# A change to a kernel

A Trainium2 kernel in raw Bass. Each change is traced through the code before it is run; then its result is given, and at the end why.

## The inputs

The reference program's inputs, by name, type and shape:

~~~text
L0_attn_x: float32 [8, 512, 128]
L0_attn_Wd_q_w: float32 [128, 64]
L0_attn_Wd_q_b: float32 [64]
L0_attn_Wu_q_w: float32 [64, 128]
L0_attn_Wu_q_b: float32 [128]
L0_attn_Wq_r_w: float32 [64, 128]
L0_attn_Wq_r_b: float32 [128]
L0_attn_Wk_r_w: float32 [128, 128]
L0_attn_Wk_r_b: float32 [128]
L0_attn_Wd_kv_w: float32 [128, 64]
L0_attn_Wd_kv_b: float32 [64]
L0_attn_Wu_k_w: float32 [64, 128]
L0_attn_Wu_k_b: float32 [128]
L0_attn_Wu_v_w: float32 [64, 128]
L0_attn_Wu_v_b: float32 [128]
L0_attn_Wo_w: float32 [128, 128]
L0_attn_Wo_b: float32 [128]
L0_ffn_W_r: float32 [128, 128]
L0_ffn_W_k: float32 [128, 128]
L0_ffn_W_v: float32 [128, 128]
L0_ffn_mu_r: float32 [128]
L0_ffn_mu_k: float32 [128]
~~~

## The kernel

This version passes the check below. Parts that the changes do not touch are left out, as marked.

~~~python
from contextlib import ExitStack
import concourse.bass as bass
import numpy as np
from concourse import mybir
F32 = mybir.dt.float32
BF16 = mybir.dt.bfloat16
ACT = mybir.ActivationFunctionType
ALU = mybir.AluOpType
AX_X = mybir.AxisListType.X
P = 128
B, S, D = 8, 512, 128
H = 16
HD = D // H
DL = 64
T = S // P
UNITS = 4
# ... lines 17 to 23 stand in the diff
ROWS = 96
MAX_AT = ROWS
VW = 32
EPS = 1e-5
# ... lines 28 to 41 stand in the diff
        def sb(name, shape, dt=F32):
            return ctx.enter_context(nc.sbuf_tensor(name, shape, dt))
        def psum(name, shape, dt=F32):
# ... lines 45 to 54 stand in the diff
        x_in = [sb(f"x_in{i}", [P, T, D]) for i in range(2)]
        stats = sb("stats", [P, T, 6])
        mean_var = sb("mean_var", [P, T, 2])
        var_eps = sb("var_eps", [P, T])
# ... lines 59 to 65 stand in the diff
        full = {n: sb(f"{n}_full", [P, S]) for n in "qk"}
        rest = {n: sb(f"{n}_rest", [P, S]) for n in "qk"}
        parts = {n: sb(f"{n}_parts", [P, 3, S], BF16) for n in "qk"}
        q_stack = [sb(f"q_stack{i}", [P, H, S], BF16) for i in range(2)]
        k_stack = [sb(f"k_stack{i}", [P, H, S], BF16) for i in range(2)]
        vals = [sb(f"vals{i}", [P, T, H, VW]) for i in range(2)]
# ... lines 72 to 76 left out
        zeros = sb("zeros", [P, HPU * T])
# ... lines 78 to 83 left out
        attnT = sb("attnT", [P, S])
        mix_a = {n: sb(f"mix_a_{n}", [P, S]) for n in "rk"}
        mix_b = {n: sb(f"mix_b_{n}", [P, S]) for n in "rk"}
        mixed = {n: sb(f"mixed_{n}", [P, S]) for n in "rk"}
        gate = sb("gate", [P, T, D])
        relu = sb("relu", [P, S])
        relu_sq = sb("relu_sq", [P, S])
        gated = sb("gated", [P, T, D])
        x_bias = sb("x_bias", [P, T, D])
        base = [sb(f"base{i}", [P, T, D]) for i in range(2)]
        y = sb("y", [P, T, D])
        ps_max = [psum(f"ps_max{i}", [P, 2, S]) for i in range(2)]
        ps_exp = [psum(f"ps_exp{g}", [P, S]) for g in range(2)]
        ps_pv = psum("ps_pv", [P, S])
# ... lines 98 to 110 stand in the diff
        pv_spill = nc.dram_tensor("pv_spill", (UNITS, HPU, VW, S), F32, kind="Internal").ap()
        rden_spill = nc.dram_tensor("rden_spill", (H, S), F32, kind="Internal").ap()
        ident_in = sem("ident_in")
        consts_in = sem("consts_in")
        fills = sem("fills")
# ... lines 116 to 121 stand in the diff
        mv_ready = sem("mv_ready")
# ... lines 123 to 132 stand in the diff
        part1_ready = {n: sem(f"{n}_part1_ready") for n in "qk"}
        part2_ready = {n: sem(f"{n}_part2_ready") for n in "qk"}
        spilled = {n: sem(f"{n}_spilled") for n in "qk"}
        stacked = {n: sem(f"{n}_stacked") for n in "qk"}
        mix_half = sem("mix_half")
        mixed_ready = {n: sem(f"mixed_{n}_ready") for n in "rk"}
        relu_sq_ready = sem("relu_sq_ready")
# ... lines 140 to 148 left out
        pv_done = sem("pv_done")
# ... lines 150 to 155 left out
        attn_ready = sem("attn_ready")
# ... lines 157 to 173 left out
        def ended(b):
            return isinstance(b, int) and b == B
        def first(b):
            return isinstance(b, int) and b == 0
# ... lines 178 to 180 left out
        def _(sp):
            def value(count):
                if not isinstance(count, int):
                    sp.compute_val(count)
# ... lines 185 to 190 stand in the diff
                if not (isinstance(n, int) and n == 0):
                    sp.wait_ge(stacked[name], copies_read)
                for part in range(3):
                    sp.dma_start(spills[name][part].rearrange("d h q -> h d q"),
                                 parts[name][:, part, :]).then_inc(spilled[name], DMA)
            def stack(name, n, par):
                scores_read = value(SPB * (n - 1))
                sp.wait_ge(spilled[name], 3 * DMA * (n + 1))
                if not (isinstance(n, int) and n < 2):
                    sp.wait_ge(scores_ready[1], scores_read)
                dst = (q_stack if name == "q" else k_stack)[par]
                at = 0
                for q_part, count in RUNS:
                    if name == "q":
                        src = spills[name][q_part:q_part + 1].to_broadcast([count, HD, H, S])
                    else:
                        src = spills[name][0:count]
                    sp.dma_start(dst[at:at + HD * count, :, :], src).then_inc(stacked[name], DMA)
                    at += HD * count
# ... lines 210 to 231 left out
            def spread_inverse(b):
# ... lines 233 to 237 left out
                sp.dma_start(rden[:, :], src).then_inc(rden_spread, DMA)
            def store(b):
                sp.wait_ge(taken["out"], b + 1)
                sp.dma_start(out_view[b], y[:, :, :]).then_inc(stored, DMA)
            def body(b, par):
                for o, c, cpar, s in steps(b, par):
                    more = not last(b)
                    if o == 0 and more:
                        load_x(b + 1, 1 - par)
                    if o % STEPS == 3 and softmax_begun(c) and s >= STEPS:
                        spill_pv(c, s // STEPS - 1)
# ... lines 249 to 278 stand in the diff
                stack(name, 0, 0)
            batches(sp, body)
            spill_pv(B - 1, UNITS - 1)
            gather(B - 1)
            spread_inverse(B - 1)
            store(B - 1)
            sp.wait_ge(stored, DMA * B)
        CONSTS = 6 * DMA
# ... lines 287 to 364 stand in the diff
                    pe.wait_ge(stacked["q"], STACKS * DMA * (b + 1))
                if not (first(b) and r < 2):
                    pe.wait_ge(row_max, SPB * b + r - 1)
                for g in range(2):
                    head, qt = 2 * (r // T) + g, r % T
                    last_mm = mm(ps_max[r % 2][:, g, :], q_stack[par][0:ROWS, head, qt * P:(qt + 1) * P],
                                 k_stack[par][0:ROWS, head, :], start=True, stop=True)
                last_mm.then_inc(raw_scores, 1)
            def scores_for_exp(b, par, s, g):
                u, kt, pp = s // STEPS, s % STEPS // 2, s % 2
                if s % STEPS == 0 and g == 0:
                    pe.wait_ge(max_stacked[u % 2], DMA * (UNITS // 2 * b + u // 2 + 1))
# ... lines 377 to 381 left out
            def probs_values(b, par, u, kt):
# ... lines 383 to 385 left out
                for j in range(HPU):
                    last_mm = mm(ps_pv[VW * j:VW * (j + 1), :], vals[par][:, kt, HPU * u + j, :],
# ... lines 388 to 395 left out
            def body(b, par):
                n, more = b + 1, not last(b)
                for o, c, cpar, s in steps(b, par):
# ... lines 399 to 403 left out
                    if softmax_begun(c):
# ... lines 405 to 408 left out
                        elif s % STEPS == 1 and s > 1:
                            probs_values(c, cpar, u - 1, T - 1)
                        elif s == 1 and not first(c):
                            probs_values(c - 1, 1 - cpar, UNITS - 1, T - 1)
# ... lines 413 to 492 stand in the diff
                    act.wait_ge(stacked[name], STACKS * DMA * n)
                activation(parts[name][:, 0, :], full[name][:, :], ACT.Copy).then_inc(part0_ready[name], 1)
            def part1(name, n):
                act.wait_ge(rest_ready[name], n + 1)
                activation(parts[name][:, 1, :], rest[name][:, :], ACT.Copy).then_inc(part1_ready[name], 1)
            def take_max(b, u):
                act.wait_ge(ready["max"], UNITS * b + u + 1)
                if not (first(b) and u < 2):
                    act.wait_ge(max_stacked[u % 2], DMA * (UNITS // 2 * b + u // 2))
                activation(max_rows[u % 2][:, :], ps_misc_bf[0:COLS_MAX, 0:P], ACT.Copy).then_inc(taken["max"], 1)
            def take_ffn_r(n):
                act.wait_ge(ready["ffn_r"], n + 1)
                if not (isinstance(n, int) and n == 0):
                    act.wait_ge(taken["ffn_v"], n)
                activation(gate[:, :, :], tok("ffn_r", n), ACT.Tanh, scale=0.5).then_inc(taken["ffn_r"], 1)
# ... lines 508 to 512 left out
            def softmax_exp(b, s):
                for g in range(2):
                    act.wait_ge(scores_ready[g], SPB * b + s + 1)
                    if g == 0 and not (first(b) and s < STEPS):
                        act.wait_ge(pv_done, T * (UNITS * b + s // STEPS - 1) + s % STEPS // 2 + 1)
                    activation(probs[:, s % STEPS, g, :], ps_exp[g][:, :], ACT.Exp,
                               scale=SCALE).then_inc(probs_ready[g], 1)
            def take_pv(b, u):
                act.wait_ge(pv_done, T * (UNITS * b + u + 1))
                if not (first(b) and u < 2):
                    act.wait_ge(pv_spilled[u % 2], DMA * (UNITS // 2 * b + u // 2))
                activation(pv[u % 2][:, :], ps_pv[:, :], ACT.Copy).then_inc(pv_taken, 1)
# ... lines 525 to 531 stand in the diff
                        if s % STEPS == 2 and s > 2:
                            take_pv(c, s // STEPS - 1)
                        elif s == 2 and not first(c):
                            take_pv(c - 1, UNITS - 1)
# ... lines 536 to 562 stand in the diff
            batches(act, body)
            take_pv(B - 1, UNITS - 1)
        @block.vector
        def _(dve):
            vec = nc.vector
            def layer_norm_stats(n, par):
                dve.wait_ge(x_landed, DMA * (n + 1))
                for t in range(T):
                    last_op = vec.bn_stats(stats[:, t, :], x_in[par][:, t, :])
                last_op.then_inc(stats_ready, 1)
            def mean_variance(n):
                for t in range(T):
                    last_op = vec.bn_aggr(mean_var[:, t, :], stats[:, t, :])
                last_op.then_inc(mv_ready, 1)
                dve.wait_ge(mv_ready, n + 1)
                vec.tensor_scalar(var_eps[:, :], mean_var[:, :, 1], EPS, None, ALU.add).then_inc(var_ready, 1)
            def layer_norm(n, par):
                dve.wait_ge(rstd_ready, n + 1)
                if not (isinstance(n, int) and n == 0):
                    dve.wait_ge(ready["xT"], n)
                for t in range(T):
# ... lines 584 to 616 stand in the diff
                if not (isinstance(n, int) and n == 0):
                    dve.wait_ge(base_ready, n)
                vec.scalar_tensor_tensor(gated[:, :, :], gate[:, :, :], 1.0, tok("ffn_v", n),
                                         ALU.add, ALU.mult).then_inc(taken["ffn_v"], 1)
            def invert(b):
                dve.wait_ge(pv_gathered, 2 * DMA * (b + 1))
                if not first(b):
                    dve.wait_ge(rden_spilled, DMA * b)
                vec.reciprocal(rden_c[:, :], den[:, :]).then_inc(rden_ready, 1)
            def normalise(b):
                dve.wait_ge(rden_spread, DMA * (b + 1))
# ... lines 628 to 636 left out
            def reduce_rows(b, r):
# ... lines 638 to 642 left out
                dst = neg_max[unit % 2][:, :].rearrange("p (h t) -> p h t", t=T)
# ... lines 644 to 651 left out
            def body(b, par):
                n, more = b + 1, not last(b)
                for o, c, cpar, s in steps(b, par):
                    if more and o == 1:
                        dve.wait_ge(stats_ready, n + 1)
                    ahead(c, s)
                    if not first(b) and not ended(b):
                        if o == 15:
# ... lines 660 to 666 stand in the diff
                            layer_norm_stats(n, 1 - par)
                        if o == 1:
# ... lines 669 to 688 stand in the diff
            vec.memset(xT[:, 0:1], 0.0).then_inc(fills, 1)
            layer_norm_stats(0, 0)
            dve.wait_ge(stats_ready, 1)
            mean_variance(0)
# ... lines 693 to 713 stand in the diff
            normalise(B - 1)
            finish(B - 1, 1)
        @block.gpsimd
        def _(pool):
            gp = nc.gpsimd
# ... lines 719 to 726 stand in the diff
                                 ALU.add).then_inc(rot_ready[name], 1)
            def rest_after_part0(name, n):
                pool.wait_ge(part0_ready[name], n + 1)
                gp.tensor_tensor(rest[name][:, :], full[name][:, :], parts[name][:, 0, :],
# ... lines 731 to 735 left out
            def split_max(unit, u):
                pool.wait_ge(row_max, STEPS * (unit + 1))
# ... lines 738 to 751 left out
            def mix(name, n):
                mu, omu = (MU_R, OMU_R) if name == "r" else (MU_K, OMU_K)
                gp.tensor_scalar(mix_a[name][:, :], xT[:, 1:1 + S], cols[:, mu:mu + 1], 0.0,
                                 ALU.mult, ALU.add)
                gp.tensor_scalar(mix_b[name][:, :], xT[:, 0:S], cols[:, omu:omu + 1], 0.0,
                                 ALU.mult, ALU.add).then_inc(mix_half, 1)
                pool.wait_ge(mix_half, 2 * n + (1 if name == "r" else 2))
                if not (isinstance(n, int) and n == 0):
                    pool.wait_ge(ready[f"ffn_{name}"], n)
                gp.tensor_tensor(mixed[name][:, :], mix_a[name][:, :], mix_b[name][:, :],
                                 ALU.add).then_inc(mixed_ready[name], 1)
            def square(n):
                pool.wait_ge(taken["ffn_k"], n + 1)
                if not (isinstance(n, int) and n == 0):
                    pool.wait_ge(ready["ffn_v"], n)
# ... lines 767 to 773 stand in the diff
                pool.wait_ge(x_bias_ready, n + 1)
                if not (isinstance(n, int) and n < 2):
                    pool.wait_ge(taken["out"], n - 1)
                gp.tensor_tensor(base[par][:, :, :], x_bias[:, :, :], gated[:, :, :],
                                 ALU.add).then_inc(base_ready, 1)
# ... lines 779 to 807 stand in the diff
            def clear_stacks(par):
                gp.memset(q_stack[par][:, :, :].bitcast(F32), 0.0)
                gp.memset(k_stack[par][:, :, :].bitcast(F32), 0.0).then_inc(cleared, 1)
                pool.wait_ge(cleared, 2 * par + 2)
                gp.memset(k_stack[par][MAX_AT:P, :, :].bitcast(F32), TWO_ONES).then_inc(cleared, 1)
                pool.wait_ge(cleared, 2 * par + 3)
            gp.memset(max_cols[:, :], 0.0)
            gp.memset(zeros[:, :], 0.0).then_inc(cleared, 1)
# ... lines 816 to 831 stand in the diff
            batches(pool, body)
def kernel(**inputs):
    import ml_dtypes
# ... lines 835 to 860 stand in the diff
    sign = np.where(np.arange(D) % 2 == 0, -1.0, 1.0).astype(np.float32)[:, None]
# ... lines 862 to 868 stand in the diff
    args = [nc.dram_tensor(k, v.shape, mybir.dt.from_np(v.dtype), kind="ExternalInput").ap()
            for k, v in arrays.items()]
    out = nc.dram_tensor("out_dram", (B, S, D), F32, kind="ExternalOutput").ap()
    build(nc, *args, out)
    r = run_bass_kernel_spmd(nc, [arrays], core_ids=[0])
    return r.results[0]["out_dram"]
~~~

## The check

Each version is built for the chip and then run in the instruction-level simulator with its race detector on. The run must end, and the outputs must be finite and agree with the reference within bounds. A version can fail by a data race, a semaphore race, a deadlock, NaN or inf, wrong values, a read of memory that it has not written, or a refusal by the build. The simulator fills memory that was never written with NaN and refuses most reads of bytes that still belong to an earlier tile.

## Change 1, to the kernel above

~~~diff
--- before.py
+++ after.py
@@ -17,7 +17,7 @@
 HPU = H // UNITS
 STEPS = 8
 SPB = UNITS * STEPS
-LEAD = 12
+LEAD = 14
 RUNS = ((0, 3), (1, 2), (2, 1))
 PRODUCTS = sum(n for _, n in RUNS)
 USED = PRODUCTS * HD
@@ -28,14 +28,15 @@
 SCALE = 1.0 / float(H + DL + DL) ** 0.5
 TWO_ONES = float(np.array([0x3F803F80], np.uint32).view(np.float32)[0])
 DMA = 16
-DOWN, KROPE, KROPE_ROT, OUT, FFN_R, FFN_K, FFN_V, IDENT = range(8)
-UP, QROPE, QROPE_ROT = range(3)
+DOWN_T, KROPE, OUT, FFN_R, FFN_K, FFN_V, IDENT = range(7)
+UP, QROPE = range(2)
 UP_V = 1
-B_DOWN, B_UQ, B_QR, B_QR_ROT, B_UK, B_KR, B_KR_ROT, MU_R, MU_K, OMU_R, OMU_K = range(11)
+F_Q, F_QROPE, F_K, F_V = range(4)
+B_DOWN, B_KR, B_UQ, B_QR, B_UK, B_UV, MU_R, MU_K, OMU_R, OMU_K = range(10)
 STACKS = len(RUNS)
 DCH = S * H // P
 COLS_MAX = 3 * HPU * T
-def build(nc, x, w_sq_dram, w_lat_dram, cols_dram, rows_dram, trig_dram, ident_dram, out):
+def build(nc, x, w_sq_dram, w_lat_dram, cols_dram, row_o_dram, trig_dram, ident_dram, out):
     x_view = x.rearrange("b (t p) c -> b p t c", p=P)
     out_view = out.rearrange("b (t p) c -> b p t c", p=P)
     with ExitStack() as ctx:
@@ -45,10 +46,14 @@
             return ctx.enter_context(nc.psum_tensor(name, shape, dt))
         def sem(name):
             return ctx.enter_context(nc.semaphore(name))
-        w_sq = sb("w_sq", [P, 8, P])
-        w_lat = sb("w_lat", [P, 3, P])
-        cols = sb("cols", [P, 11])
-        rows = sb("rows", [P, 2, P])
+        w_sq = sb("w_sq", [P, 7, P])
+        w_lat = sb("w_lat", [P, 2, P])
+        w_fold = sb("w_fold", [P, 4, P])
+        cols = sb("cols", [P, 10])
+        b_fold = sb("b_fold", [P, 4])
+        bv_wide = sb("bv_wide", [P, P])
+        row_o = sb("row_o", [P, P])
+        row_sum = sb("row_sum", [P, P])
         trig = sb("trig", [P, 2, S])
         ident_bf = sb("ident_bf", [P, P], BF16)
         half = sb("half", [P, T])
@@ -59,7 +64,8 @@
         rstd = sb("rstd", [P, T])
         xn = sb("xn", [P, T, D])
         xT = sb("xT", [P, 1 + S])
-        latT = sb("latT", [P, S])
+        pre = {n: sb(f"{n}_pre", [P, S]) for n in "qk"}
+        swapped = {n: sb(f"{n}_swapped", [P, S]) for n in "qk"}
         rot_c = {n: sb(f"{n}_rot_c", [P, S]) for n in "qk"}
         rot_s = {n: sb(f"{n}_rot_s", [P, S]) for n in "qk"}
         rot = {n: sb(f"{n}_rot", [P, S]) for n in "qk"}
@@ -98,13 +104,14 @@
         ps_misc = psum("ps_misc", [P, S])
         ps_misc_bf = ps_misc[:, :].bitcast(BF16)
         first_bank = {
-            "xT": ps_misc[:, :], "k_cos": ps_exp[0][:, :], "k_sin": ps_exp[1][:, :], "lat": ps_pv[:, :],
-            "k_lin": ps_max[0][:, 0, :], "q_cos": ps_max[0][:, 1, :], "q_sin": ps_max[1][:, 0, :],
-            "q_lin": ps_max[1][:, 1, :], "vals": ps_misc[:, :], "ffn_r": ps_exp[0][:, :],
-            "ffn_k": ps_exp[1][:, :], "ffn_v": ps_pv[:, :],
+            "xT": ps_misc[:, :], "k_rope": ps_exp[0][:, :], "q_rope": ps_exp[1][:, :],
+            "k_lin": ps_max[0][:, 0, :], "q_lin": ps_max[0][:, 1, :], "vals": ps_pv[:, :],
+            "ffn_r": ps_misc[:, :], "ffn_k": ps_exp[0][:, :], "ffn_v": ps_exp[1][:, :],
         }
+        ps_fold = ps_max[1][:, 0, :].rearrange("p (k c) -> p k c", k=4)
+        ps_bias = ps_max[1][:, 1, :]
         def bank(job, n):
-            return first_bank[job] if isinstance(n, int) and n == 0 else ps_misc[:, :]
+            return first_bank[job] if job != "out" and isinstance(n, int) and n == 0 else ps_misc[:, :]
         def tok(job, n):
             return bank(job, n).rearrange("p (t c) -> p t c", t=T)
         spills = {n: nc.dram_tensor(f"{n}_spill", (3, HD, H, S), BF16, kind="Internal").ap() for n in "qk"}
@@ -116,6 +123,7 @@
         vals_filled = sem("vals_filled")
         cleared = sem("cleared")
         halved = sem("halved")
+        bv_ready = sem("bv_ready")
         omu_ready = sem("omu_ready")
         x_landed = sem("x_landed")
         stats_ready = sem("stats_ready")
@@ -123,10 +131,12 @@
         var_ready = sem("var_ready")
         rstd_ready = sem("rstd_ready")
         xn_ready = sem("xn_ready")
-        JOBS = ("xT", "k_cos", "k_sin", "lat", "k_lin", "q_cos", "q_sin", "q_lin", "vals",
+        JOBS = ("xT", "k_rope", "q_rope", "vals", "k_lin", "q_lin", "fold", "bias", "row",
                 "ffn_r", "ffn_k", "ffn_v", "out", "max")
         ready = {n: sem(f"{n}_ready") for n in JOBS}
         taken = {n: sem(f"{n}_taken") for n in JOBS}
+        swap_in = {n: sem(f"{n}_swap_in") for n in "qk"}
+        rot_halves = {n: sem(f"{n}_rot_halves") for n in "qk"}
         rot_ready = {n: sem(f"{n}_rot_ready") for n in "qk"}
         part0_ready = {n: sem(f"{n}_part0_ready") for n in "qk"}
         rest_ready = {n: sem(f"{n}_rest_ready") for n in "qk"}
@@ -185,6 +195,13 @@
                 return count
             def load_x(n, par):
                 sp.dma_start(x_in[par][:, :, :], x_view[n]).then_inc(x_landed, DMA)
+            def swap(name, n):
+                halves_read = value(n)
+                sp.wait_ge(taken[f"{name}_rope"], n + 1)
+                if not (isinstance(n, int) and n == 0):
+                    sp.wait_ge(rot_ready[name], halves_read)
+                for side in range(2):
+                    sp.dma_start(swapped[name][side:P:2, :], pre[name][1 - side:P:2, :]).then_inc(swap_in[name], DMA)
             def spill(name, n):
                 copies_read = value(STACKS * DMA * n)
                 sp.wait_ge(part2_ready[name], n + 1)
@@ -249,30 +266,37 @@
                     elif o == 11 and not first(b):
                         spill_pv(b - 1, UNITS - 1)
                         gather(b - 1)
-                    if o % STEPS == 6 and not ended(b):
+                    if o % STEPS == 4 and not ended(b):
                         stack_max(UNITS * b + o // STEPS, o // STEPS, par,
-                                  x_read=b + 1 if o == 30 else None)
+                                  x_read=b + 1 if o == 28 else None)
                     if more:
+                        if o == 7:
+                            swap("k", b + 1)
+                        if o == 9:
+                            swap("q", b + 1)
                         if o == 16:
                             spill("k", b + 1)
                         if o == 17:
                             stack("k", b + 1, 1 - par)
-                        if o == 22:
+                        if o == 19:
                             spill("q", b + 1)
+                        if o == 20:
                             stack("q", b + 1, 1 - par)
                     if not first(b) and not ended(b):
-                        if o == 16:
+                        if o == 15:
                             spread_inverse(b - 1)
-                        if o == 25:
+                        if o == 27:
                             store(b - 1)
             sp.dma_start(x_in[0][:, :, :], x_view[0]).then_inc(x_landed, DMA)
             sp.dma_start(w_sq[:, IDENT, :], w_sq_dram[:, IDENT, :]).then_inc(ident_in, DMA)
             sp.dma_start(w_sq[:, 0:IDENT, :], w_sq_dram[:, 0:IDENT, :]).then_inc(consts_in, DMA)
             sp.dma_start(w_lat[:, :, :], w_lat_dram).then_inc(consts_in, DMA)
-            sp.dma_start(cols[:, 0:9], cols_dram).then_inc(consts_in, DMA)
+            sp.dma_start(cols[:, 0:OMU_R], cols_dram).then_inc(consts_in, DMA)
             sp.dma_start(trig[:, :, :], trig_dram).then_inc(consts_in, DMA)
-            sp.dma_start(rows[:, :, :], rows_dram).then_inc(consts_in, DMA)
+            sp.dma_start(row_o[:, :], row_o_dram).then_inc(consts_in, DMA)
             sp.dma_start(ident_bf[:, :], ident_dram).then_inc(consts_in, DMA)
+            swap("k", 0)
+            swap("q", 0)
             sp.wait_ge(cleared, 3)
             for name in "kq":
                 spill(name, 0)
@@ -287,78 +311,70 @@
         @block.tensor
         def _(pe):
             mm = nc.tensor.matmul
-            def project(job, n, w, rhs):
-                mm(bank(job, n), w, rhs, start=True, stop=True).then_inc(ready[job], 1)
+            HALVES = ((0, 2), (2, 4))
+            WHOLE = (0, T)
+            def project(job, n, w, rhs, tiles=WHOLE):
+                at = slice(tiles[0] * P, tiles[1] * P)
+                last_mm = mm(bank(job, n)[:, at], w, rhs[:, at], start=True, stop=True)
+                if tiles[1] == T:
+                    last_mm.then_inc(ready[job], 1)
+            def project_tokens(job, n, lhs, w, tiles=WHOLE):
+                for t in range(*tiles):
+                    last_mm = mm(tok(job, n)[:, t, :], lhs[:, t * P:(t + 1) * P], w, start=True, stop=True)
+                if tiles[1] == T:
+                    last_mm.then_inc(ready[job], 1)
+            def bank_free(job_before, n):
+                if not (isinstance(n, int) and n == 0):
+                    pe.wait_ge(taken[job_before], n + 1)
             def transpose_x(n):
                 pe.wait_ge(xn_ready, n + 1)
                 if not (isinstance(n, int) and n == 0):
-                    pe.wait_ge(taken["ffn_v"], n)
+                    pe.wait_ge(taken["max"], UNITS * (n - 1) + 1)
                 for t in range(T):
                     last_mm = nc.tensor.transpose(tok("xT", n)[:, t, :], xn[:, t, :], w_sq[:, IDENT, :])
                 last_mm.then_inc(ready["xT"], 1)
-            def bank_free(job_before, n):
-                if not (isinstance(n, int) and n == 0):
-                    pe.wait_ge(taken[job_before], n + 1)
-            def k_cos(n, after_max=False):
+            def k_rope(n):
                 pe.wait_ge(taken["xT"], n + 1)
-                if after_max:
-                    pe.wait_ge(taken["max"], UNITS * (n - 1) + 1)
-                project("k_cos", n, w_sq[:, KROPE, :], xT[:, 1:1 + S])
-            def k_sin(n):
-                bank_free("k_cos", n)
-                project("k_sin", n, w_sq[:, KROPE_ROT, :], xT[:, 1:1 + S])
-            def latents(n):
-                bank_free("k_sin", n)
-                project("lat", n, w_sq[:, DOWN, :], xT[:, 1:1 + S])
+                project("k_rope", n, w_sq[:, KROPE, :], xT[:, 1:1 + S])
+            def q_rope(n):
+                bank_free("k_rope", n)
+                project("q_rope", n, w_fold[:, F_QROPE, :], xT[:, 1:1 + S])
+            def values(n):
+                bank_free("q_rope", n)
+                project_tokens("vals", n, xT[:, 1:1 + S], w_fold[:, F_V, :])
             def k_lin(n):
-                pe.wait_ge(taken["lat"], n + 1)
-                project("k_lin", n, w_lat[DL:P, UP, :], latT[DL:P, :])
-            def q_cos(n, after_max=False):
-                if after_max:
+                if not (isinstance(n, int) and n == 0):
                     pe.wait_ge(taken["max"], UNITS * (n - 1) + 2)
-                project("q_cos", n, w_lat[0:DL, QROPE, :], latT[0:DL, :])
-            def q_sin(n):
-                bank_free("q_cos", n)
-                project("q_sin", n, w_lat[0:DL, QROPE_ROT, :], latT[0:DL, :])
+                project("k_lin", n, w_fold[:, F_K, :], xT[:, 1:1 + S])
             def q_lin(n):
-                bank_free("q_sin", n)
-                project("q_lin", n, w_lat[0:DL, UP, :], latT[0:DL, :])
-            def values(n):
-                bank_free("q_lin", n)
-                for t in range(T):
-                    last_mm = mm(tok("vals", n)[:, t, :], latT[DL:P, t * P:(t + 1) * P], w_lat[DL:P, UP_V, :],
-                                 start=True, stop=True)
-                last_mm.then_inc(ready["vals"], 1)
-            def ffn_r(n, before):
-                pe.wait_ge(*before)
-                pe.wait_ge(mixed_ready["r"], n + 1)
-                for t in range(T):
-                    last_mm = mm(tok("ffn_r", n)[:, t, :], mixed["r"][:, t * P:(t + 1) * P], w_sq[:, FFN_R, :],
-                                 start=True, stop=True)
-                last_mm.then_inc(ready["ffn_r"], 1)
-            def ffn_k(n, before=None):
-                if before is not None:
-                    pe.wait_ge(*before)
-                pe.wait_ge(mixed_ready["k"], n + 1)
-                project("ffn_k", n, w_sq[:, FFN_K, :], mixed["k"][:, :])
-            def ffn_v(n, before):
-                pe.wait_ge(*before)
-                pe.wait_ge(relu_sq_ready, n + 1)
-                for t in range(T):
-                    last_mm = mm(tok("ffn_v", n)[:, t, :], relu_sq[:, t * P:(t + 1) * P], w_sq[:, FFN_V, :],
-                                 start=True, stop=True)
-                last_mm.then_inc(ready["ffn_v"], 1)
+                bank_free("k_lin", n)
+                project("q_lin", n, w_fold[:, F_Q, :], xT[:, 1:1 + S])
+            def ffn_r(n, tiles=WHOLE):
+                if tiles[0] == 0:
+                    bank_free("q_lin", n)
+                    pe.wait_ge(mixed_ready["r"], n + 1)
+                project_tokens("ffn_r", n, mixed["r"][:, :], w_sq[:, FFN_R, :], tiles)
+            def ffn_k(n, tiles=WHOLE):
+                if tiles[0] == 0:
+                    if not (isinstance(n, int) and n == 0):
+                        pe.wait_ge(taken["max"], UNITS * (n - 1) + 3)
+                    pe.wait_ge(mixed_ready["k"], n + 1)
+                project("ffn_k", n, w_sq[:, FFN_K, :], mixed["k"][:, :], tiles)
+            def ffn_v(n, tiles=WHOLE):
+                if tiles[0] == 0:
+                    if not (isinstance(n, int) and n == 0):
+                        pe.wait_ge(taken["max"], UNITS * n)
+                    pe.wait_ge(relu_sq_ready, n + 1)
+                project_tokens("ffn_v", n, relu_sq[:, :], w_sq[:, FFN_V, :], tiles)
             def transpose_max(unit, before):
                 pe.wait_ge(*before)
                 pe.wait_ge(max_parts_ready, unit + 1)
                 nc.tensor.transpose(ps_misc_bf[:, 0:P], max_cols[:, :], ident_bf[:, :]).then_inc(ready["max"], 1)
-            def out_projection(b, before):
-                pe.wait_ge(*before)
-                pe.wait_ge(attn_ready, b + 1)
-                for t in range(T):
-                    last_mm = mm(ps_misc[:, t * P:(t + 1) * P], attnT[:, t * P:(t + 1) * P], w_sq[:, OUT, :],
-                                 start=True, stop=True)
-                last_mm.then_inc(ready["out"], 1)
+            def out_projection(b, tiles=WHOLE, before=None):
+                if tiles[0] == 0:
+                    pe.wait_ge(*before)
+                    pe.wait_ge(attn_ready, b + 1)
+                project_tokens("out", b, attnT[:, :], w_sq[:, OUT, :], tiles)
             def scores_for_max(b, par, r):
                 if r == 0:
                     pe.wait_ge(stacked["k"], STACKS * DMA * (b + 1))
@@ -413,80 +429,93 @@
                     if not ended(b):
                         jobs(b, n, more, o)
             def maxima(b, n, more, o):
-                if o == 6:
-                    transpose_max(UNITS * b, (taken["xT"], n + 1) if more else (taken["ffn_v"], b + 1))
-                if o == 14:
-                    transpose_max(UNITS * b + 1, (taken["k_lin"], n + 1) if more
+                if o == 4:
+                    transpose_max(UNITS * b, (taken["ffn_v"], b + 1))
+                if o == 12:
+                    transpose_max(UNITS * b + 1, (taken["vals"], n + 1) if more
                                   else (taken["max"], UNITS * b + 1))
-                if o == 22:
-                    transpose_max(UNITS * b + 2, (taken["vals"], n + 1) if more
+                if o == 20:
+                    transpose_max(UNITS * b + 2, (taken["ffn_r"], n + 1) if more
                                   else (taken["max"], UNITS * b + 2))
-                if o == 30:
-                    transpose_max(UNITS * b + 3, (taken["ffn_k"], n + 1) if more
-                                  else (taken["out"], b))
+                if o == 28:
+                    transpose_max(UNITS * b + 3, (taken["ffn_k"], n + 1) if first(b) else (taken["out"], b))
             def jobs(b, n, more, o):
-                if o == 24 and not first(b):
-                    out_projection(b - 1, (taken["ffn_r"], n + 1) if more else (taken["max"], UNITS * b + 3))
                 if more:
                     if o == 4:
                         transpose_x(n)
                     if o == 6:
-                        k_cos(n, True)
+                        k_rope(n)
                     if o == 8:
-                        k_sin(n)
+                        q_rope(n)
                     if o == 10:
-                        latents(n)
+                        values(n)
                     if o == 12:
                         k_lin(n)
                     if o == 14:
-                        q_cos(n, True)
-                    if o == 16:
-                        q_sin(n)
-                    if o == 18:
                         q_lin(n)
-                    if o == 20:
-                        values(n)
-                    if o == 22:
-                        ffn_r(n, (taken["max"], UNITS * b + 3))
-                    if o == 26:
-                        ffn_k(n, (taken["ffn_r"], n + 1) if first(b) else (taken["out"], b))
-                    if o == 30:
-                        ffn_v(n, (taken["max"], UNITS * b + 4))
+                    if o in (16, 18):
+                        ffn_r(n, HALVES[(o - 16) // 2])
+                    if o in (20, 22):
+                        ffn_k(n, HALVES[(o - 20) // 2])
+                    if o in (28, 30):
+                        ffn_v(n, HALVES[(o - 28) // 2])
+                if o in (24, 26) and not first(b):
+                    out_projection(b - 1, HALVES[(o - 24) // 2],
+                                   (taken["ffn_k"], n + 1) if more else (taken["max"], UNITS * b + 3))
             pe.wait_ge(ident_in, DMA)
             transpose_x(0)
             pe.wait_ge(consts_in, CONSTS)
-            k_cos(0)
-            k_sin(0)
-            latents(0)
+            for half, at in enumerate((0, DL)):
+                last_mm = mm(ps_fold[:, 2 * half:2 * half + 2, :], w_sq[at:at + DL, DOWN_T, :],
+                             w_lat[at:at + DL, :, :], start=True, stop=True)
+            last_mm.then_inc(ready["fold"], 1)
+            k_rope(0)
+            for half, at in enumerate((0, DL)):
+                for which in range(2):
+                    last_mm = mm(ps_bias[:, 2 * half + which:2 * half + which + 1], w_lat[at:at + DL, which, :],
+                                 cols[at:at + DL, B_DOWN:B_DOWN + 1], start=True, stop=True)
+            last_mm.then_inc(ready["bias"], 1)
+            pe.wait_ge(taken["fold"], 1)
+            q_rope(0)
             k_lin(0)
-            q_cos(0)
-            q_sin(0)
             q_lin(0)
             values(0)
-            ffn_r(0, (taken["k_cos"], 1))
+            pe.wait_ge(bv_ready, 1)
+            mm(ps_bias[:, 0:P], bv_wide[:, :], w_sq[:, OUT, :], start=True, stop=True).then_inc(ready["row"], 1)
+            ffn_r(0)
+            pe.wait_ge(taken["k_rope"], 1)
             ffn_k(0)
+            pe.wait_ge(taken["row"], 1)
             for r in range(LEAD - STEPS):
                 scores_for_max(0, 0, r)
             pe.wait_ge(halved, 1)
-            ffn_v(0, (taken["lat"], 1))
+            pe.wait_ge(taken["q_rope"], 1)
+            ffn_v(0)
             batches(pe, body)
             probs_values(B - 1, 1, UNITS - 1, T - 1)
-            out_projection(B - 1, (taken["max"], UNITS * B))
+            out_projection(B - 1, WHOLE, (taken["max"], UNITS * B))
         @block.scalar
         def _(act):
             activation = nc.scalar.activation
             def take_xT(n):
                 act.wait_ge(ready["xT"], n + 1)
                 if not (isinstance(n, int) and n == 0):
-                    act.wait_ge(ready["lat"], n)
+                    act.wait_ge(ready["q_lin"], n)
                     act.wait_ge(mixed_ready["k"], n)
                 activation(xT[:, 1:1 + S], bank("xT", n), ACT.Copy).then_inc(taken["xT"], 1)
-            def take_latents(n):
-                act.wait_ge(ready["lat"], n + 1)
-                if not (isinstance(n, int) and n == 0):
-                    act.wait_ge(ready["vals"], n)
-                activation(latT[:, :], bank("lat", n), ACT.Identity,
-                           bias=cols[:, B_DOWN:B_DOWN + 1]).then_inc(taken["lat"], 1)
+            def take_rope(name, n):
+                act.wait_ge(ready[f"{name}_rope"], n + 1)
+                if not (isinstance(n, int) and n == 0):
+                    act.wait_ge(rot_ready[name], n)
+                bias = cols[:, B_KR:B_KR + 1] if name == "k" else b_fold[:, F_QROPE:F_QROPE + 1]
+                activation(pre[name][:, :], bank(f"{name}_rope", n), ACT.Identity,
+                           bias=bias).then_inc(taken[f"{name}_rope"], 1)
+            def take_values(n, par):
+                act.wait_ge(ready["vals"], n + 1)
+                if not (isinstance(n, int) and n < 2):
+                    act.wait_ge(pv_done, T * UNITS * (n - 1))
+                activation(vals[par][:, :, :, :].rearrange("p t h c -> p (t h) c")[:, :, 0:HD],
+                           bank("vals", n).rearrange("p (h d) -> p h d", d=HD), ACT.Copy).then_inc(taken["vals"], 1)
             def part0(name, n):
                 act.wait_ge(taken[f"{name}_lin"], n + 1)
                 if not (isinstance(n, int) and n == 0):
@@ -525,7 +554,7 @@
             def body(b, par):
                 n, more = b + 1, not last(b)
                 for o, c, cpar, s in steps(b, par):
-                    if o % STEPS == 6 and not ended(b):
+                    if o % STEPS == 4 and not ended(b):
                         take_max(b, o // STEPS)
                     if softmax_begun(c):
                         softmax_exp(c, s)
@@ -536,27 +565,36 @@
                     if more:
                         if o == 4:
                             take_xT(n)
+                        if o == 6:
+                            take_rope("k", n)
+                        if o == 8:
+                            take_rope("q", n)
                         if o == 10:
-                            take_latents(n)
+                            take_values(n, 1 - par)
                         if o == 13:
                             part0("k", n)
                         if o == 15:
                             part1("k", n)
-                        if o == 19:
                             part0("q", n)
-                        if o == 20:
+                        if o == 17:
                             part1("q", n)
+                        if o == 18:
+                            take_ffn_r(n)
                         if o == 22:
-                            take_ffn_r(n)
-                        if o == 26:
                             take_ffn_k(n)
             act.wait_ge(fills, 1)
             take_xT(0)
             act.wait_ge(consts_in, CONSTS)
-            take_latents(0)
+            act.wait_ge(ready["fold"], 1)
+            activation(w_fold[:, :, :], ps_fold, ACT.Copy).then_inc(taken["fold"], 1)
+            take_rope("k", 0)
+            act.wait_ge(taken["bias"], 1)
+            take_rope("q", 0)
+            act.wait_ge(vals_filled, 1)
             part0("k", 0)
+            part0("q", 0)
+            take_values(0, 0)
             part1("k", 0)
-            part0("q", 0)
             part1("q", 0)
             take_ffn_r(0)
             take_ffn_k(0)
@@ -584,33 +622,14 @@
                     last_op = vec.tensor_scalar(xn[:, t, :], x_in[par][:, t, :], mean_var[:, t, 0:1],
                                                 rstd[:, t:t + 1], ALU.subtract, ALU.mult)
                 last_op.then_inc(xn_ready, 1)
-            def rope_half(name, which, n):
-                job = f"{name}_{which}"
-                dve.wait_ge(ready[job], n + 1)
-                if not (isinstance(n, int) and n == 0):
-                    dve.wait_ge(rot_ready[name], n)
-                bias = {"q_cos": B_QR, "q_sin": B_QR_ROT, "k_cos": B_KR, "k_sin": B_KR_ROT}[job]
-                dst = (rot_c if which == "cos" else rot_s)[name]
-                vec.scalar_tensor_tensor(dst[:, :], bank(job, n), cols[:, bias:bias + 1],
-                                         trig[:, 0 if which == "cos" else 1, :],
-                                         ALU.add, ALU.mult).then_inc(taken[job], 1)
             def add_linear(name, n):
                 dve.wait_ge(ready[f"{name}_lin"], n + 1)
                 dve.wait_ge(rot_ready[name], n + 1)
                 if not (isinstance(n, int) and n == 0):
                     dve.wait_ge(rest_ready[name], n)
-                bias = B_UQ if name == "q" else B_UK
-                vec.scalar_tensor_tensor(full[name][:, :], bank(f"{name}_lin", n), cols[:, bias:bias + 1],
+                bias = F_Q if name == "q" else F_K
+                vec.scalar_tensor_tensor(full[name][:, :], bank(f"{name}_lin", n), b_fold[:, bias:bias + 1],
                                          rot[name][:, :], ALU.add, ALU.add).then_inc(taken[f"{name}_lin"], 1)
-            def take_values(n, par):
-                dve.wait_ge(ready["vals"], n + 1)
-                if not (isinstance(n, int) and n < 2):
-                    dve.wait_ge(pv_done, T * UNITS * (n - 1))
-                for t in range(T):
-                    last_op = vec.tensor_tensor(vals[par][:, t, :, 0:HD],
-                                                tok("vals", n)[:, t, :].rearrange("p (h d) -> p h d", d=HD),
-                                                rows[:, 0, :].rearrange("p (h d) -> p h d", d=HD), ALU.add)
-                last_op.then_inc(taken["vals"], 1)
             def take_ffn_v(n):
                 dve.wait_ge(ready["ffn_v"], n + 1)
                 dve.wait_ge(taken["ffn_r"], n + 1)
@@ -660,7 +679,7 @@
                             invert(b - 1)
                         if o == 21:
                             normalise(b - 1)
-                        if o == 24:
+                        if o == 26:
                             finish(b - 1, 1 - par)
                     if more:
                         if o == 0:
@@ -669,20 +688,10 @@
                             mean_variance(n)
                         if o == 2:
                             layer_norm(n, 1 - par)
-                        if o == 6:
-                            rope_half("k", "cos", n)
-                        if o == 8:
-                            rope_half("k", "sin", n)
                         if o == 12:
                             add_linear("k", n)
                         if o == 14:
-                            rope_half("q", "cos", n)
-                        if o == 16:
-                            rope_half("q", "sin", n)
-                        if o == 18:
                             add_linear("q", n)
-                        if o == 20:
-                            take_values(n, 1 - par)
                         if o == 30:
                             take_ffn_v(n)
             vec.memset(half[:, :], -0.5)
@@ -693,21 +702,22 @@
             layer_norm(0, 0)
             vec.memset(vals[0][:, :, :, :], 1.0).then_inc(vals_filled, 1)
             dve.wait_ge(consts_in, CONSTS)
-            rope_half("k", "cos", 0)
-            rope_half("k", "sin", 0)
+            dve.wait_ge(ready["bias"], 1)
+            vec.tensor_tensor(b_fold[:, :], ps_bias[:, 0:4], cols[:, B_UQ:B_UV + 1],
+                              ALU.add).then_inc(taken["bias"], 1)
             vec.tensor_scalar(cols[:, OMU_R:OMU_K + 1], cols[:, MU_R:MU_K + 1], -1.0, 1.0,
                               ALU.mult, ALU.add).then_inc(omu_ready, 1)
             vec.tensor_scalar(w_sq[:, FFN_V, :], w_sq[:, FFN_V, :], 0.5, None, ALU.mult).then_inc(halved, 1)
+            dve.wait_ge(taken["bias"], 1)
+            vec.tensor_scalar(bv_wide[:, :], w_sq[:, IDENT, :], 0.0, b_fold[:, F_V:F_V + 1],
+                              ALU.mult, ALU.add).then_inc(bv_ready, 1)
             add_linear("k", 0)
-            rope_half("q", "cos", 0)
-            rope_half("q", "sin", 0)
             add_linear("q", 0)
-            dve.wait_ge(vals_filled, 1)
-            take_values(0, 0)
+            dve.wait_ge(ready["row"], 1)
+            vec.tensor_tensor(row_sum[:, :], ps_bias[:, 0:P], row_o[:, :], ALU.add).then_inc(taken["row"], 1)
             vec.memset(vals[1][:, :, :, :], 1.0).then_inc(vals_filled, 1)
             for r in range(LEAD - STEPS):
                 reduce_rows(0, r)
-            dve.wait_ge(vals_filled, 2)
             take_ffn_v(0)
             batches(dve, body)
             invert(B - 1)
@@ -719,8 +729,15 @@
             def inverse_std(n):
                 pool.wait_ge(var_ready, n + 1)
                 gp.tensor_tensor(rstd[:, :], var_eps[:, :], half[:, :], ALU.pow).then_inc(rstd_ready, 1)
+            def cos_half(name, n):
+                pool.wait_ge(taken[f"{name}_rope"], n + 1)
+                gp.tensor_tensor(rot_c[name][:, :], pre[name][:, :], trig[:, 0, :], ALU.mult)
+            def sin_half(name, n):
+                pool.wait_ge(swap_in[name], 2 * DMA * (n + 1))
+                gp.tensor_tensor(rot_s[name][:, :], swapped[name][:, :], trig[:, 1, :],
+                                 ALU.mult).then_inc(rot_halves[name], 1)
             def add_halves(name, n):
-                pool.wait_ge(taken[f"{name}_sin"], n + 1)
+                pool.wait_ge(rot_halves[name], n + 1)
                 if not (isinstance(n, int) and n == 0):
                     pool.wait_ge(taken[f"{name}_lin"], n)
                 gp.tensor_tensor(rot[name][:, :], rot_c[name][:, :], rot_s[name][:, :],
@@ -767,7 +784,7 @@
                 gp.tensor_tensor(relu_sq[:, :], relu[:, :], relu[:, :], ALU.mult).then_inc(relu_sq_ready, 1)
             def residual(n, par):
                 for t in range(T):
-                    last_op = gp.tensor_tensor(x_bias[:, t, :], x_in[par][:, t, :], rows[:, 1, :], ALU.add)
+                    last_op = gp.tensor_tensor(x_bias[:, t, :], x_in[par][:, t, :], row_sum[:, :], ALU.add)
                 last_op.then_inc(x_bias_ready, 1)
             def add_gated(n, par):
                 pool.wait_ge(taken["ffn_v"], n + 1)
@@ -779,29 +796,32 @@
             def body(b, par):
                 n, more = b + 1, not last(b)
                 for o, c, cpar, s in steps(b, par):
-                    if o % STEPS == 4 and not ended(b):
+                    if o % STEPS == 2 and not ended(b):
                         split_max(UNITS * b + o // STEPS, o // STEPS)
                     if more:
                         if o == 1:
                             inverse_std(n)
-                        if o == 8:
-                            add_halves("k", n)
+                        if o == 7:
+                            cos_half("k", n)
                             mix("r", n)
                         if o == 9:
-                            mix("k", n)
+                            sin_half("k", n)
+                            add_halves("k", n)
+                            cos_half("q", n)
+                        if o == 11:
+                            sin_half("q", n)
+                            add_halves("q", n)
                         if o == 13:
                             rest_after_part0("k", n)
                         if o == 15:
                             part2("k", n)
-                        if o == 16:
-                            add_halves("q", n)
-                        if o == 19:
                             rest_after_part0("q", n)
-                        if o == 20:
+                        if o == 17:
                             part2("q", n)
-                        if o == 26:
+                            mix("k", n)
+                        if o == 22:
                             square(n)
-                        if o == 28:
+                        if o == 24:
                             residual(n, 1 - par)
                         if o == 30:
                             add_gated(n, 1 - par)
@@ -816,16 +836,22 @@
             pool.wait_ge(fills, 1)
             inverse_std(0)
             clear_stacks(0)
+            pool.wait_ge(consts_in, CONSTS)
+            cos_half("k", 0)
+            sin_half("k", 0)
             add_halves("k", 0)
+            cos_half("q", 0)
+            sin_half("q", 0)
+            add_halves("q", 0)
             rest_after_part0("k", 0)
             part2("k", 0)
-            add_halves("q", 0)
             rest_after_part0("q", 0)
             part2("q", 0)
             pool.wait_ge(omu_ready, 1)
             mix("r", 0)
             mix("k", 0)
             square(0)
+            pool.wait_ge(taken["row"], 1)
             residual(0, 0)
             add_gated(0, 0)
             clear_stacks(1)
@@ -835,26 +861,21 @@
     import concourse.bacc as bacc
     from concourse.bass_utils import run_bass_kernel_spmd
     g = {k[3:]: np.asarray(v) for k, v in inputs.items()}
-    swap = np.arange(D).reshape(-1, 2)[:, ::-1].ravel()
     def w(name):
         return g[name]
     w_sq = np.stack([
-        np.concatenate([w("attn_Wd_q_w"), w("attn_Wd_kv_w")], axis=1),
-        w("attn_Wk_r_w"), w("attn_Wk_r_w")[:, swap], w("attn_Wo_w"),
+        np.concatenate([w("attn_Wd_q_w"), w("attn_Wd_kv_w")], axis=1).T, w("attn_Wk_r_w"), w("attn_Wo_w"),
         w("ffn_W_r").T, w("ffn_W_k").T, w("ffn_W_v").T, np.eye(D, dtype=np.float32),
     ], axis=1)
     w_lat = np.stack([
         np.concatenate([w("attn_Wu_q_w"), w("attn_Wu_k_w")], axis=0),
         np.concatenate([w("attn_Wq_r_w"), w("attn_Wu_v_w")], axis=0),
-        np.concatenate([w("attn_Wq_r_w")[:, swap], np.zeros((DL, D), np.float32)], axis=0),
     ], axis=1)
     cols = np.stack([
         np.concatenate([w("attn_Wd_q_b"), w("attn_Wd_kv_b")]),
-        w("attn_Wu_q_b"), w("attn_Wq_r_b"), w("attn_Wq_r_b")[swap],
-        w("attn_Wu_k_b"), w("attn_Wk_r_b"), w("attn_Wk_r_b")[swap],
+        w("attn_Wk_r_b"), w("attn_Wu_q_b"), w("attn_Wq_r_b"), w("attn_Wu_k_b"), w("attn_Wu_v_b"),
         w("ffn_mu_r"), w("ffn_mu_k"),
     ], axis=1)
-    rows = np.stack([np.broadcast_to(w("attn_Wu_v_b"), (P, D)), np.broadcast_to(w("attn_Wo_b"), (P, D))], axis=1)
     theta = (np.float32(10000.0) ** (np.float32(-2.0) * np.arange(D // 2, dtype=np.float32))
              / np.float32(D // 2)).astype(np.float32)
     angle = (np.arange(S, dtype=np.float32)[None, :] * np.repeat(theta, 2)[:, None]).astype(np.float32)
@@ -862,7 +883,7 @@
     trig = np.stack([np.cos(angle), np.sin(angle) * sign], axis=1).astype(np.float32)
     arrays = {
         "x_dram": g["attn_x"], "w_sq_dram": w_sq, "w_lat_dram": w_lat, "cols_dram": cols,
-        "rows_dram": rows, "trig_dram": trig, "ident_dram": np.eye(P).astype(ml_dtypes.bfloat16),
+        "row_o_dram": np.broadcast_to(w("attn_Wo_b"), (P, D)), "trig_dram": trig, "ident_dram": np.eye(P).astype(ml_dtypes.bfloat16),
     }
     arrays = {k: np.ascontiguousarray(v) for k, v in arrays.items()}
     nc = bacc.Bacc("TRN2", target_bir_lowering=False, num_devices=1)
~~~

### Trace

1. Hunks in order.
- `LEAD` 12 to 14; index names: `DOWN_T..IDENT` = 0..6, `F_Q..F_V` = 0..3, `cols` has 10 columns.
- New SBUF: `w_fold`, `b_fold`, `bv_wide`, `row_o`, `row_sum`, `pre`, `swapped`; `latT` and `rows` removed.
- `first_bank` remapped; `ps_fold` = `ps_max[1][:, 0, :]` viewed [P, 4, 128], one bank; `ps_bias` = `ps_max[1][:, 1, :]`, the next bank.
- New semaphores `bv_ready`, `swap_in`, `rot_halves`; jobs `fold`, `bias`, `row`, `k_rope`, `q_rope`.
- SP: `swap` with partition-step-2 DMAs; `stack_max`, spill, stack and store offsets moved.
- PE: `project`/`project_tokens` with halves; prologue gains fold, bias and row matmuls; `maxima` and `jobs` retimed.
- ACT: `take_rope`, `take_values` (moved from DVE), copy of `ps_fold` into `w_fold`.
- DVE: `rope_half` removed; `b_fold`, `bv_wide`, `row_sum` written; wait `vals_filled` 2 removed.
- POOL: `cos_half`, `sin_half`; `residual` reads `row_sum`.
- Host: `w_sq` transposed down weight, `cols` 8 columns, `row_o_dram`.

2. Shapes and constants. The prologue keeps six DMAs on `consts_in`, so `CONSTS = 6 * DMA` = 96 holds. `cols[:, 0:OMU_R]` is 8 columns and the host stacks 8. `w_sq` has 7 planes on both sides, `w_lat` 2. `cols[:, B_UQ:B_UV + 1]` is columns 2..5: uq, qr, uk, uv, the order of `F_Q, F_QROPE, F_K, F_V`.

3. Fold matmuls, run by hand. `half=0, at=0`: stationary `w_sq[0:64, DOWN_T, :]`, moving `w_lat[0:64, :, :]`, output `ps_fold[:, 0:2, :]`, columns 0..255, partitions 0..127. `half=1, at=64`: stationary `w_sq[64:128, DOWN_T, :]`, moving `w_lat[64:128, :, :]`, output columns 256..511 of the same 2 KiB bank, the same partitions. The values are right: Wd_q·Wu_q, Wd_q·Wq_r, Wd_kv·Wu_k, Wd_kv·Wu_v. The second `start=True` clears bits only, and nothing accumulates.

4. Do these two matmuls sit on different row tiles of the array? The Trainium skill's page "TensorE: Matmul & The Clock Gate" states that the row position follows the operands' start partition in SBUF, and that small-K matmuls in distinct row groups run concurrently, starting a few nanoseconds apart. Here K = 64 at partitions 0 and 64, so the rows differ. Between the two, the loop holds no wait; only `last_mm.then_inc(ready["fold"], 1)` follows. The Trainium skill's page "PSUM — Partial Sum Buffer" states that different row tiles may not access one bank at the same time, that software must synchronise them, and that such writes into one bank and quadrant raise the collision error at four or more fp32 columns. Each of these writes 256 columns on all four quadrants. Program order of start and finish does not stop the overlap. This is an unguarded PSUM bank conflict, present on every schedule.

5. Did the earlier version have the same pattern unguarded? Its half-height matmuls in the prologue went to separate banks (`k_lin` to `ps_max[0][:, 0, :]`, `q_cos` to `ps_max[0][:, 1, :]`), and in the loop a `taken` wait stood between users of `ps_misc`. The back-to-back pair is new.

6. Bias matmuls: outputs `ps_bias[:, 0:1]`, `[:, 1:2]` from rows 0..63, then `[:, 2:3]`, `[:, 3:4]` from rows 64..127, one bank, no wait between the second and third. It is the same conflict with one column each, met after the fold pair. DVE reads only after `ready["bias"]` 1. The row matmul overwrites `ps_bias[:, 0:P]` after `bv_ready` 1, which follows `dve.wait_ge(taken["bias"], 1)`; that reuse is closed.

7. Other prologue banks. `q_rope(0)` follows `pe.wait_ge(taken["fold"], 1)`, so `w_fold` is written. `ffn_r(0)` writes `ps_misc` with `bank_free` skipped, but `k_rope(0)` already waited `taken["xT"]` 1. `ffn_k(0)` reuses `ps_exp[0]` after `taken["k_rope"]` 1, `ffn_v(0)` reuses `ps_exp[1]` after `taken["q_rope"]` 1. `scores_for_max` r=0 writes `ps_max[0]`: `stacked["k"]` and `stacked["q"]` descend from `add_linear`, which read those banks. r=1 writes `ps_max[1]` after `taken["fold"]` and `taken["row"]`. `ps_pv` reuse: `take_values(0, 0)` precedes every exp on ACT; the waits of `probs_values` are left out.

8. The `ps_misc` chain for b=0, n=1. o=4: `transpose_max(0)` waits `taken["ffn_v"]` 1, then `transpose_x(1)` waits `taken["max"]` 1; ACT runs `take_max` before `take_xT`. o=6 `taken["xT"]` 2; o=8 `taken["k_rope"]` 2; o=10 `taken["q_rope"]` 2; o=12 `taken["vals"]` 2, then `taken["max"]` 2; o=14 `taken["k_lin"]` 2; o=16 `taken["q_lin"]` 2; o=20 `taken["ffn_r"]` 2, `taken["max"]` 3; o=28 `taken["ffn_k"]` 2, `taken["max"]` 4. For b=3: `out_projection(2)` at o=24 waits `taken["ffn_k"]` 5, o=28 waits `taken["out"]` 3, raised by `finish(2)` at o=26. For b=7: maxima chain on `taken["max"]` 29, 30, the projection on 31, then `taken["out"]` 7. No other `ps_misc` writer falls between two halves. This assumes `maxima` precedes `jobs` within a step; that call is left out.

9. `swap`. `swapped[0::2]` takes `pre[1::2]` and the reverse, so all 128 partitions are written, the step lying in dim 0. Whether the builder accepts a partition step of 2 on a DMA, the Trainium skill does not say. `sin_half` waits `swap_in` 32(n+1), the full count of both DMAs; the next pair issues only after `rot_ready` n, so no increment fills in early. `take_rope` overwrites `pre` after `rot_ready` n, which descends from `swap_in` and from `rot_halves`.

10. POOL halves. `cos_half` carries no increment; `add_halves` waits `rot_halves` n+1 from the later `sin_half`, and each core keeps its own 16 partitions. The overwrite of `rot_c` at trip n follows `taken[rope]` n+1, which follows `rot_ready` n. `trig` is covered by the new `consts_in` wait.

11. `xT` and `vals`. `take_xT(n)` waits `ready["q_lin"]` n, the last PE reader, and `mixed_ready["k"]` n. `take_values(0, 0)` follows `vals_filled` 1. `take_values(1, 1)` has no `vals_filled` 2 wait, yet `ready["vals"]` 2 descends from `taken["ffn_v"]` 1 and `xn_ready` 2, both later DVE instructions than `memset(vals[1])`, which orders it through DVE's queue.

12. Value bias. `bv_wide[k, m]` = b_v[k], so the row matmul gives b_v·Wo on every partition; softmax rows sum to one, so moving it into `row_sum` is exact. `residual(0, 0)` waits `taken["row"]` 1.

13. Weighing. The loop chain, the swap and the arithmetic close. The fold pair of step 4 writes one bank from row tiles 0 and 64 with no wait between, on every schedule, as the first PE work after the constants land; the bias group repeats it. A refusal of the strided DMA would come earlier but rests on unknown builder behaviour. The forecast is a PSUM bank conflict at the fold matmuls.

Verdict before the run: it fails with a data race (chance of passing: 22 in 100).

### Result

The version failed with a data race.

~~~text
PsumBankConflict: PSUM bank conflict (core 0): PE WRITE(ps_max1) and the earlier PE WRITE(ps_max1) both use PSUM bank 2, partitions 0-31, and nothing orders them: the earlier instruction is PE instruction #5 and engine PE is only synchronized with PE instructions through #0. PSUM collision: two Tensor Engine matmuls from different row tiles (stationary operands at SBUF partitions 0 and 64, tiling mode 64x128) write the same PSUM bank quadrant (partitions 0-127 and 0-127) without ordering. The PE array runs different row tiles of one tiling mode concurrently; on trn2 this is NRT error 1004 (PSUM_COLLISION) at 4 or more fp32 columns per matmul and silently wrong sums at 1-2 columns.
Prior Instruction I-366 :  PE Matmult wait:S[consts_in]>=96 out=[dt.float32@ps_max1_set:[[1024, 128], [1, 256]]] in=[dt.float32@w_lat_set:[[256, 64], [1, 256]], dt.float32@w_sq_set:[[896, 64], [1, 128]]] start_tensor_calc=True stop_tensor_calc=True tile_size=(64, 128) tile_position=(0, 0) 
Current Instruction I-367 :  PE Matmult out=[dt.float32@ps_max1_set+256:[[1024, 128], [1, 256]]] in=[dt.float32@w_lat_set+16384:[[256, 64], [1, 256]], dt.float32@w_sq_set+57344:[[896, 64], [1, 128]]] start_tensor_calc=True stop_tensor_calc=True tile_size=(64, 128) tile_position=(64, 0)  update:S[fold_ready]++1
~~~

## Trying a fix

Steps 4 and 6 found it. I-366 and I-367 are the fold matmuls at stationary partitions 0 and 64, both in `ps_max1`, bank 2; nothing orders them. A repair needs a completion wait between row tiles, in the fold loop and the bias loop, and readers counting both increments.

~~~diff
--- before.py
+++ after.py
@@ -469,5 +469,6 @@
                 last_mm = mm(ps_fold[:, 2 * half:2 * half + 2, :], w_sq[at:at + DL, DOWN_T, :],
                              w_lat[at:at + DL, :, :], start=True, stop=True)
-            last_mm.then_inc(ready["fold"], 1)
+                last_mm.then_inc(ready["fold"], 1)
+                pe.wait_ge(ready["fold"], half + 1)
             k_rope(0)
             for half, at in enumerate((0, DL)):
@@ -475,5 +476,6 @@
                     last_mm = mm(ps_bias[:, 2 * half + which:2 * half + which + 1], w_lat[at:at + DL, which, :],
                                  cols[at:at + DL, B_DOWN:B_DOWN + 1], start=True, stop=True)
-            last_mm.then_inc(ready["bias"], 1)
+                last_mm.then_inc(ready["bias"], 1)
+                pe.wait_ge(ready["bias"], half + 1)
             pe.wait_ge(taken["fold"], 1)
             q_rope(0)
@@ -586,5 +588,5 @@
             take_xT(0)
             act.wait_ge(consts_in, CONSTS)
-            act.wait_ge(ready["fold"], 1)
+            act.wait_ge(ready["fold"], 2)
             activation(w_fold[:, :, :], ps_fold, ACT.Copy).then_inc(taken["fold"], 1)
             take_rope("k", 0)
@@ -703,5 +705,5 @@
             vec.memset(vals[0][:, :, :, :], 1.0).then_inc(vals_filled, 1)
             dve.wait_ge(consts_in, CONSTS)
-            dve.wait_ge(ready["bias"], 1)
+            dve.wait_ge(ready["bias"], 2)
             vec.tensor_tensor(b_fold[:, :], ps_bias[:, 0:4], cols[:, B_UQ:B_UV + 1],
                               ALU.add).then_inc(taken["bias"], 1)
~~~

Each row-64 group now starts only after the row-0 group has raised its semaphore, and its own increment comes after that wait, so no count is ambiguous. `w_fold` and `b_fold` are read from PSUM only at count 2. The new waits depend on earlier PE work alone and cannot deadlock. The run ended early in the prologue, so a fault in the retimed loop or the left-out lines may still be hidden. Chance of passing: 70 in 100.

The patched version passed the check.

The run confirms that waits between the row tiles remove the reported conflict, and no second fault showed; the patched version was not run on a chip. A wait is not the only possible repair, as the text before the patch has it: outputs of the two row tiles in separate banks would also remove the conflict. The patch cures the fault and keeps the folded weights. The overlap of the two row tiles is given up. The waits at `half` 1 add order that this fault does not need, since they hold later PE work. The bias hunk mends a second place, but no run tested it alone.

## Why change 1 failed

The deciding rule is in the message and in the Trainium skill's "PSUM — Partial Sum Buffer": different row tiles may not write one bank and quadrant at once, and software must order them. The original kernel's half-height matmuls were protected by separate banks in `first_bank` and by `taken` waits in the loop.

A run on a chip would go wrong too: that page gives error 1004 at four or more columns, against 256 here, and silently wrong sums at the bias group's single column.

The trace in hindsight. The forecast before the first run was right. Step 4 decided it, with step 3's columns. One statement in step 11 is false for the prologue: there `values(0)` reads `xT` after `q_lin(0)`, so `ready["q_lin"]` 1 does not mark the last PE reader. `take_xT(1)` is still covered, because it also waits `ready["xT"]` 2, raised by a transpose issued later on the PE than `values(0)`. Step 6's second conflict was never reported by a run, because the fold pair stopped the failing version first; the patched version guards both. The result settles step 9's doubt for the build: the step-2 `swap` DMA was accepted; its behaviour on a chip is not run. Step 7 (`probs_values` waits) and step 8 (`maxima` before `jobs`) rested on left-out lines. Step 11 inferred the completion of `memset(vals[1])` from later DVE increments; the patched version keeps that ordering and passes, which settles the simulator only.

To carry over. When a change leaves matmuls from different row tiles with no wait between them (here operands at partitions 0 and 64, with K = 64), work out the PSUM bank and quadrants of each output. Disjoint columns of one bank are not enough: row tiles of one tiling mode whose outputs share a bank and quadrant need to be kept apart or ordered, for instance by separate banks, or by a semaphore wait or an explicit drain between the writes.
